# A change to a kernel

A Trainium2 kernel in raw Bass. Each change is traced through the code before it is run; then its result is given, and at the end why.

## The inputs

From the reference program:

~~~python
kernel_name = 'mk_flamingo_gated_d1_seqx_r4_9f9e9b'
~~~

The reference program's inputs, by name, type and shape:

~~~text
x: float32 [4, 1024, 256]
ctx_1024: float32 [4, 154, 256]
g_xattn: float32 [1]
g_ffn: float32 [1]
L0_xattn_Wq: float32 [256, 256]
L0_xattn_bq: float32 [256]
L0_xattn_Wk: float32 [256, 256]
L0_xattn_bk: float32 [256]
L0_xattn_Wv: float32 [256, 256]
L0_xattn_bv: float32 [256]
L0_xattn_Wo: float32 [256, 256]
L0_xattn_bo: float32 [256]
L0_ffn_W1: float32 [256, 1024]
L0_ffn_b1: float32 [1024]
L0_ffn_A1: float32 [3, 256, 8]
L0_ffn_B1: float32 [3, 8, 1024]
L0_ffn_R1: float32 [256, 3]
L0_ffn_W2: float32 [1024, 256]
L0_ffn_b2: float32 [256]
L0_ffn_A2: float32 [3, 1024, 8]
L0_ffn_B2: float32 [3, 8, 256]
L0_ffn_R2: float32 [1024, 3]
~~~

## The kernel

This version passes the check below. Parts that the changes do not touch are left out, as marked.

~~~python
from contextlib import ExitStack
import numpy as np
import concourse.bass as bass
from concourse import mybir
F32 = mybir.dt.float32
F32R = mybir.dt.float32r
ACT = mybir.ActivationFunctionType
ALU = mybir.AluOpType
AX = mybir.AxisListType
B, T, E, S, H = 4, 1024, 256, 154, 16
D = E // H
HID, NE, R = 1024, 3, 8
P = 128
CH = 512
UB = T // CH
TT = CH // P
FT = E // P
HT = HID // P
NG = H // 2
NQ = H // 4
SR = S - P
ZC = 28
NL = NE * R
W2N = E + ZC
HR = 64
KM = 6
LR = 96
# ... lines 28 to 31 left out
        self.sem, self.per = sem, per
    def at(self, n, k=None):
        return self.per * n + (self.per if k is None else k)
def build(nc, x, ctx_in, wq, wkv, wo, w1, w2, a1, lora, tables, turns, out):
    with ExitStack() as stack:
        def sb(name, shape, dt=F32):
            return stack.enter_context(nc.sbuf_tensor(name, shape, dt))
        def count(name, per):
            return Count(stack.enter_context(nc.semaphore(name)), per)
        x_ln = sb("x_ln", [P, TT, E])
        x1 = sb("x1", [P, 2, TT, E])
        xn = sb("xn", [P, TT, E])
        xT_hi = sb("xT_hi", [P, FT, CH], F32R)
        xT_lo = sb("xT_lo", [P, FT, CH], F32R)
# ... lines 46 to 50 left out
        qT = sb("qT", [P, NG, CH], F32R)
        max_t = sb("max_t", [P, TT, 2, H // 2], F32R)
        max_f = split[0:H // 2, NQ * 512:].rearrange("p (f t) -> p f t", f=2)
        probs = sb("probs", [P, 8, CH])
        probs_r = sb("probs_r", [P, NQ, CH])
        q_c, q_s = probs[:, 0:2, :], probs[:, 2:4, :]
        qh = probs[:, 4:6, :].bitcast(F32R)
        ql = q_c.bitcast(F32R)
# ... lines 59 to 61 left out
        wq_hi, wq_lo = (sb(f"wq_{n}", [P, FT, E], F32R) for n in ("hi", "lo"))
        wkv_sb = sb("wkv_sb", [P, FT, 2 * E])
        wo_hi, wo_lo = (sb(f"wo_{n}", [P, 2, E], F32R) for n in ("hi", "lo"))
        a1_sb = sb("a1_sb", [P, FT, 32])
        w1_hi, w1_lo = (sb(f"w1_{n}", [P, FT, HID], F32R) for n in ("hi", "lo"))
        w2_hi, w2_lo = (sb(f"w2_{n}", [P, HT, W2N], F32R) for n in ("hi", "lo"))
        lora_sb = sb("lora_sb", [LR, HID + E], F32R)
        km = sb("km", [P, NG, 2, S], F32R)
        kr = sb("kr", [P, NG * (P + 32)], F32R)
        v_sb = sb("v_sb", [P, H, 32])
        vr_sb = sb("vr_sb", [P, 4, 32])
# ... lines 73 to 78 stand in the diff
        turn = sb("turn", [P, UB, 2, CH])
        ident_r = sb("ident_r", [P, P], F32R)
# ... lines 81 to 86 left out
        half = sb("half", [P, TT])
        eps = sb("eps", [P, TT])
        pace = sb("pace", [P, 1])
        gate = sb("gate", [P, 2])
# ... lines 91 to 106 left out
        bv_b, bo_b = cols(E), cols(E)
        g_b, bk_c, bq_c = cols(2), cols(2), cols(2)
        psX = stack.enter_context(nc.psum_tensor("psX", [P, 4, CH], F32))
        psF = stack.enter_context(nc.psum_tensor("psF", [P, 3, CH], F32))
        psO = stack.enter_context(nc.psum_tensor("psO", [P, CH], F32))
# ... lines 112 to 133 left out
        tab_loaded = count("tab_loaded", 16)
# ... lines 135 to 138 left out
        w_lo = {n: count(f"{n}_lo", 1) for n in w_loaded}
        const_p = count("const_p", 1)
        const_v = count("const_v", 1)
        gate_ready = count("gate_ready", 1)
        gbo_ready = count("gbo_ready", 1)
        ln1_stat, ln1_agg = count("ln1_stat", TT), count("ln1_agg", TT)
        ln1_eps, ln1_rstd, ln1_out = count("ln1_eps", 1), count("ln1_rstd", 2), count("ln1_out", TT)
# ... lines 146 to 149 left out
        xT_ps, xT_lo_s = count("xT_ps", FT), count("xT_lo_s", FT)
        xT_hi_a, xT_hi_v = count("xT_hi_a", 1), count("xT_hi_v", 1)
        x2T_ps, x2T_hi_s, x2T_lo_s = count("x2T_ps", FT), count("x2T_hi_s", FT), count("x2T_lo_s", FT)
# ... lines 153 to 158 stand in the diff
        maxT_s, max_rows = ([count(f"{n}{f}", per) for f in range(2)] for n, per in (("maxT_s", 1), ("max_rows", 16)))
        sc_ps, sc_exp = count("sc_ps", 10), count("sc_exp", 10)
        pv_ps, pv_t = count("pv_ps", NQ), count("pv_t", NQ)
# ... lines 162 to 173 left out
        k_high_s, k_low_s = count("k_high_s", 1), count("k_low_s", 1)
        k_rows, kr_rows = count("k_rows", 192), count("kr_rows", 192)
# ... lines 176 to 178 left out
        out_d = out.rearrange("b (u p k) e -> b u p k e", u=UB, k=TT)
        q6, q7 = probs[:, 6, :], probs[:, 7, :]
# ... lines 181 to 188 stand in the diff
                  {"w1": (w1_hi, w1_lo), "wo": (wo_hi, wo_lo), "w2": (w2_hi, w2_lo),
                   "wq": (wq_hi, wq_lo)}.items()}
        halves["w2a"], halves["w2b"] = ([t[:, 0:n_w2] for t in halves["w2"]], [t[:, n_w2:] for t in halves["w2"]])
        halves["lora1"], halves["lora2"] = ([t, t[64:LR, :]] for t in (lora_sb[:, 0:HID], lora_sb[:, HID:HID + E]))
        def low_args(n):
            hi, lo = halves[n]
# ... lines 195 to 202 stand in the diff
            return (k_lo if t == 2 else k_hi)[HR * hh:HR * hh + HR, s, :].bitcast(F32)
        def km_dst(t, s, hh):
            return km[HR * hh + 2 * t + s:HR * hh + HR:8, :, hh, :].bitcast(F32)
        def rest_blocks(rows):
            return kr[rows, :].rearrange("p (g z) -> p g z", z=P + 32)[:, :, 0:SR]
        def kr_dst(t, s, hh):
            return rest_blocks(slice(HR * hh + 2 * t + s, HR * hh + HR, 8)).bitcast(F32)
        block = stack.enter_context(nc.Block())
        @block.sync
        def _(sp):
            sp.dma_start(x_ln[:, :, :], x_d[0, 0]).then_inc(x_loaded.sem, 16)
# ... lines 214 to 227 stand in the diff
                    sp.dma_start(q_dst(0, s), probs[:, 4 + s, :]).then_inc(q_rows.sem, 16)
                sp.dma_start(qT[KM::HR, :, :].bitcast(F32), zero[:, :].bitcast(F32)).then_inc(q_rows.sem, 16)
                for s in range(2):
                    sp.wait_ge(q_lo.sem, q_lo.at(c, s + 1))
                    sp.dma_start(q_dst(1, s), probs[:, s, :]).then_inc(q_rows.sem, 16)
            def rows_of_keys(b):
                if b:
# ... lines 235 to 241 stand in the diff
            def rows_of_rest_keys(b):
                if b == 0:
                    sp.wait_ge(kr_init.sem, 2)
                for t, s, hh in key_parts(range(3)):
                    sp.dma_start(kr_dst(t, s, hh), key_src(t, s, hh)[:, P:S]).then_inc(kr_rows.sem, 16)
            def rows_of_maxima(c):
                for f in range(2):
                    sp.wait_ge(maxT_s[f].sem, maxT_s[f].at(c))
                    sp.dma_start(qT[KM::HR, 4 * f:4 * f + 4, :].bitcast(F32),
# ... lines 251 to 260 stand in the diff
            rows_of_maxima(0)
            for c in range(1, B * UB):
                if c % 2 == 0:
                    rows_of_keys(c // 2)
                rows_of_queries(c)
# ... lines 266 to 269 left out
        def _(pool):
# ... lines 271 to 274 left out
            nc.gpsimd.memset(half[:, :], -0.5).then_inc(const_p.sem, 1)
# ... lines 276 to 283 left out
            def rstd(which, agg, eps_s, out_s, c):
# ... lines 285 to 292 left out
                nc.gpsimd.tensor_tensor(ln_b[:, which, :], ln_n[:, which, :], ln_r[:, which, :],
                                        ALU.mult).then_inc(out_s.sem, 1)
            def residual_base(b, u):
                pool.wait_ge(x1_loaded[u].sem, x1_loaded[u].at(b))
                for k in range(TT):
                    ins = nc.gpsimd.tensor_tensor(x1[:, u, k], x1[:, u, k], bo_b, ALU.add)
                ins.then_inc(xb_ready.sem, 1)
            def stage_low(n):
                pool.wait_ge(w_hi[n].sem, 1)
                nc.gpsimd.tensor_tensor(**low_args(n)).then_inc(w_lo[n].sem, 1)
            def step(b, u, first=False, last=False):
                c = 2 * b + u
                if not first:
                    rstd(1, ln2_agg, ln2_eps, ln2_rstd, c - 1)
# ... lines 307 to 323 stand in the diff
                step(b, 0)
                step(b, 1)
# ... lines 326 to 329 left out
        def _(act):
            def copy(out_ap, in_ap, **kw):
                return nc.scalar.activation(out_ap, in_ap, ACT.Copy, **kw)
            def stage_high(n):
                act.wait_ge(w_loaded[n].sem, 16)
                copy(halves[n][0], staged[n]).then_inc(w_hi[n].sem, 1)
            def heads_high(c, f2):
                act.wait_ge(o_back.sem, o_back.at(c, f2 + 1))
                copy(oT_hi[:, f2, :], o_t[:, f2, 1, :]).then_inc(o_hi.sem, 1)
# ... lines 339 to 341 left out
            def load(b, u, c):
                act.wait_ge(ln1_out.sem, ln1_out.at(c - 1))
                act.dma_start(x_ln[:, :, :], x_d[b, u]).then_inc(x_loaded.sem, 16)
            def reload(b, u, c, full):
# ... lines 346 to 353 stand in the diff
                act.dma_start(ctx_sb[:, 0, :], ctx_in[b, 0:P]).then_inc(ctx_loaded.sem, 16)
                act.dma_start(ctx_sb[0:SR, 1, :], ctx_in[b, P:S]).then_inc(ctx_loaded.sem, 16)
            def xT_high(c):
                act.wait_ge(xT_ps.sem, xT_ps.at(c, 1))
                copy(xT_hi[:, 0, :], psF[:, 1, :]).then_inc(xT_hi_a.sem, 1)
            def x2T_high(d, bank=2):
                for f in range(FT):
                    act.wait_ge(x2T_ps.sem, x2T_ps.at(d, f + 1))
                    copy(xT_hi[:, f, :], psX[:, bank + f, :]).then_inc(x2T_hi_s.sem, 1)
            def ctx_copy(b):
                act.wait_ge(ctxT_ps.sem, ctxT_ps.at(b))
                copy(ctxT[:, :, :], psF[:, 0, 0:2 * S].rearrange("p (f s) -> p f s", f=FT)).then_inc(ctxT_s.sem, 1)
# ... lines 366 to 372 left out
            def key_constants():
                act.wait_ge(const_p.sem, 2)
                one = [ident_0[:, HR * hh + KM:HR * hh + KM + 1].unsqueeze(2) for hh in range(2)]
                for hh in range(2):
                    copy(km[:, :, hh, :], one[hh].to_broadcast([P, NG, S])).then_inc(km_init.sem, 1)
                act.wait_ge(kr_zero.sem, 1)
                for hh in range(2):
                    rows = slice(HR * hh, HR * hh + HR)
                    copy(rest_blocks(rows), one[hh][rows].to_broadcast([HR, NG, SR])).then_inc(kr_init.sem, 1)
            def key_high(b):
                act.wait_ge(k_rot.sem, k_rot.at(b))
                copy(k_hi[:, :, :], k_c[:, :, :]).then_inc(k_high_s.sem, 1)
            def rows_of_keys(b):
                if b:
                    act.wait_ge(sc_ps.sem, sc_ps.at(2 * b - 1))
                act.wait_ge(km_init.sem, 2)
# ... lines 389 to 404 stand in the diff
                nc.scalar.activation(h_hi[:, m, :], hidden_bank(d, m), ACT.Relu).then_inc(w1_hi_s.sem, 1)
            def maxima_copy(c):
                act.wait_ge(maxT_ps.sem, maxT_ps.at(c, 1))
                copy(max_f[:, 0, :], psO[0:H // 2, :], scale=-1.0).then_inc(maxT_s[0].sem, 1)
# ... lines 409 to 412 left out
            def gate2_copy(e, pr):
                act.wait_ge(z2T_ps.sem, z2T_ps.at(e, pr + 1))
                copy(zT[:, 256 * pr:256 * pr + 256], psO[0:LR, 0:256]).then_inc(z2T_s.sem, 1)
# ... lines 416 to 418 left out
            def gate1_copy(d):
                act.wait_ge(z1T_ps.sem, z1T_ps.at(d))
                copy(zT[:, :], psO[0:LR, :]).then_inc(z1T_s.sem, 1)
            def step(b, u, first=False, second=False, last=False):
                c = 2 * b + u
                d, e = c - 1, c - 2
                full = not first and not second
                if full and not last:
# ... lines 427 to 433 stand in the diff
                    gate2_exp(e, 0)
                if full:
                    gate2_copy(e, 0)
                if not first:
                    normalise(1, x1[:, 1 - u], d, ln2_rstd, ln2_out_a, (xT_ps, c), range(2))
# ... lines 439 to 443 left out
                if not first:
                    gate1_exp(d)
                    gate1_copy(d)
                    for m in range(HT):
# ... lines 448 to 452 left out
                        if m == 5 and not last:
                            normalise(0, x_ln, c + 1, ln1_rstd, ln1_out, (x2T_ps, d))
# ... lines 455 to 469 stand in the diff
                        dst = probs_r[:, n:n + 2, :]
                    else:
# ... lines 472 to 477 stand in the diff
                        if u == 1:
                            ctx_copy(b + 1)
# ... lines 480 to 488 left out
                    heads_high(c, 1)
            act.dma_start(ctx_0[:, 0, :], ctx_in[0, 0:P]).then_inc(ctx_loaded.sem, 16)
# ... lines 491 to 505 stand in the diff
            for b in range(1, B - 1):
# ... lines 507 to 530 left out
        def _(dve):
# ... lines 532 to 560 left out
            def gates_weigh(v, e, n, i, K, e_done):
# ... lines 562 to 579 left out
                V.tensor_tensor(zs[:, K, 32:32 + NL], zg[:, K], zs[:, K, 0:NL].bitcast(F32),
                                ALU.subtract).then_inc(v.sem, 1)
            def residual(d, u):
                for j in range(2):
# ... lines 584 to 586 left out
                    V.scalar_tensor_tensor(out=x1[:, u, 2 * j:2 * j + 2, :],
                                           in0=psX[:, j, :].rearrange("p (k e) -> p k e", k=2),
                                           scalar=gate[:, 0:1], in1=x1[:, u, 2 * j:2 * j + 2, :],
                                           op0=ALU.mult, op1=ALU.add).then_inc(x1_s.sem, 1)
            def xT_split(c):
                dve.wait_ge(xT_ps.sem, xT_ps.at(c))
                V.tensor_copy(xT_hi[:, 1, :], psF[:, 2, :]).then_inc(xT_hi_v.sem, 1)
                for f, hi_s in ((1, xT_hi_v), (0, xT_hi_a)):
# ... lines 595 to 600 stand in the diff
                    V.tensor_tensor(xT_lo[:, f, :], psX[:, bank + f, :], xT_hi[:, f, :].bitcast(F32),
                                    ALU.subtract).then_inc(x2T_lo_s.sem, 1)
            def q_products(c, u):
                dve.wait_ge(turn_loaded.sem, turn_loaded.at(u))
                for s in range(2):
                    dve.wait_ge(q_ps.sem, q_ps.at(c, s + 1))
                    for dst, w in ((q_c, s), (q_s, 1 - s)):
                        V.scalar_tensor_tensor(out=dst[:, w, :], in0=q_bank(c, s), scalar=bq_c[:, s:s + 1],
                                               in1=turn[:, u, w ^ s, :], op0=ALU.add, op1=ALU.mult).then_inc(q_prod.sem, 1)
            def q_turn(c):
                dve.wait_ge(q_prod.sem, q_prod.at(c))
                for s, op in enumerate((ALU.subtract, ALU.add)):
                    V.tensor_tensor(q_c[:, s, :], q_c[:, s, :], q_s[:, s, :], op).then_inc(q_rot.sem, 1)
            def q_low(c, parts=range(2)):
                for s in parts:
                    dve.wait_ge(q_hi.sem, q_hi.at(c, s + 1))
                    V.tensor_tensor(ql[:, s, :], q_c[:, s, :], qh[:, s, :].bitcast(F32), ALU.subtract).then_inc(q_lo.sem, 1)
            def values_bias(b):
                dve.wait_ge(v_ps.sem, v_ps.at(b))
                V.tensor_tensor(v_sb[:, :, 0:D], psF[:, 2, 0:E].rearrange("p (h d) -> p h d", d=D),
                                bv_b.rearrange("p (h d) -> p h d", d=D), ALU.add).then_inc(v_evac.sem, 1)
                for j in range(4):
                    q = slice(32 * j, 32 * j + SR)
                    own = slice(4 * D * j, 4 * D * j + 4 * D)
                    V.tensor_tensor(vr_sb[q, :, 0:D],
                                    psF[q, 2, E:E + 4 * D].rearrange("p (j d) -> p j d", d=D),
                                    bv_b[q, own].rearrange("p (j d) -> p j d", d=D),
                                    ALU.add).then_inc(v_evac.sem, 1)
            def key_products(b):
                if b == 0:
                    dve.wait_ge(tab_loaded.sem, 16)
                dve.wait_ge(k_ps.sem, k_ps.at(b))
                for s in range(2):
                    for dst, w in ((k_c, s), (k_s, 1 - s)):
                        V.scalar_tensor_tensor(out=dst[:, w, :], in0=key_bank(b)[:, s, :], scalar=bk_c[:, s:s + 1],
                                               in1=turn_k[:, w ^ s, :], op0=ALU.add, op1=ALU.mult).then_inc(k_prod.sem, 1)
            def key_turn(b):
                dve.wait_ge(k_prod.sem, k_prod.at(b))
                for s, op in enumerate((ALU.subtract, ALU.add)):
                    V.tensor_tensor(k_c[:, s, :], k_c[:, s, :], k_s[:, s, :], op).then_inc(k_rot.sem, 1)
            def key_low(b):
                dve.wait_ge(k_high_s.sem, k_high_s.at(b))
                V.tensor_tensor(k_lo[:, :, :], k_c[:, :, :], k_hi[:, :, :].bitcast(F32), ALU.subtract).then_inc(k_low_s.sem, 1)
            def h_low(d, m):
                dve.wait_ge(w1_hi_s.sem, w1_hi_s.at(d, m + 1))
                V.scalar_tensor_tensor(out=h_lo[:, m, :], in0=hidden_bank(d, m), scalar=0.0,
# ... lines 647 to 653 stand in the diff
                                AX.X, ALU.max).then_inc(max_red.sem, 1)
            def copy_z2(d, k):
                n = (2, 3, 1, 4)[k] if d is LAST - 1 else (1, 2, 4, 3)[k] if d is LAST else k + 1
                dve.wait_ge(w2_ps.sem, w2_ps.at(d, n))
                z = psX[:, 2, 0:ZC] if d is LAST and k == 3 else out_bank(d, k)[:, E:W2N]
                V.tensor_copy(zc[:, k, 0:ZC], z).then_inc(g2_c.sem, 1)
            def gates2(d, pr):
                dve.wait_ge(g2_c.sem, g2_c.at(d, 3 if d is LAST - 1 and pr == 0 else 2 * pr + 2))
# ... lines 662 to 664 left out
            def finish(d, u, k):
                dve.wait_ge(y_ps.sem, y_ps.at(d, k + 1))
                V.scalar_tensor_tensor(out=x1[:, u, k, :], in0=out_bank(d, k)[:, 0:E], scalar=gate[:, 1:2],
                                       in1=x1[:, u, k, :], op0=ALU.mult, op1=ALU.add).then_inc(y_out.sem, 1)
# ... lines 669 to 683 left out
            def head_low(c, f2):
                dve.wait_ge(o_hi.sem, o_hi.at(c, f2 + 1))
                V.tensor_tensor(oT_lo[:, f2, :], o_t[:, f2, 1, :], oT_hi[:, f2, :].bitcast(F32),
                                ALU.subtract).then_inc(o_lo.sem, 1)
# ... lines 688 to 693 left out
            def gates1_weigh(d):
                gates_weigh(g1_v, g1_e, d, 1, slice(0, TT), g1_e.at(d))
# ... lines 696 to 699 left out
            def step(b, u, first=False, second=False, last=False):
                c = 2 * b + u
# ... lines 702 to 710 stand in the diff
                    head_blocks(d, 2)
                    head_blocks(d, 3)
                    head_norm(d, 1)
                    head_back(d, 1)
                    if second:
                        head_low(d, 1)
                        q_products(c, u)
                        q_turn(c)
                    else:
# ... lines 720 to 726 stand in the diff
                if full:
                    copy_z2(e, 0)
# ... lines 729 to 752 left out
                    gates2(e, 1)
                if first:
# ... lines 755 to 760 stand in the diff
                    if full:
                        finish(e, u, 2)
# ... lines 763 to 767 left out
                    for m in range(HT):
                        if m < HT - 1:
                            reduce_max(c, 2 * m + 3)
                        if m == HT - 2:
                            h_low(d, m - 1)
                            maxima_copy(c)
                        if m != HT - 3:
                            h_low(d, m)
                        if m < HT - 2:
                            reduce_max(c, 2 * m + 4)
# ... lines 778 to 784 stand in the diff
                head_blocks(c, 0)
                head_blocks(c, 1)
                head_norm(c, 0)
                head_back(c, 0)
                if u == 1 and not last:
                    key_low(b + 1)
                head_low(c, 0)
                if not last and not first:
                    q_products(c + 1, 1 - u)
# ... lines 794 to 796 left out
            dve.wait_ge(v_zero.sem, 1)
            V.memset(v_sb[:, :, DSEL:DSEL + 1], 1.0)
# ... lines 799 to 812 stand in the diff
                step(b, 0)
                step(b, 1)
# ... lines 815 to 851 left out
        def _(pe):
            mm = nc.tensor.matmul
            ident = ident_r[:, :].bitcast(F32)
            def tokens(k):
                return slice(P * k, P * k + P)
            def transpose_x(c, banks, src_s, ps, steady=False):
                pe.wait_ge(src_s.sem, src_s.at(c))
                for f in range(FT):
                    if steady:
                        pe.wait_ge(w1_lo_s.sem, w1_lo_s.at(c - 2, HT - 1 + f))
                    for k in range(TT):
                        ins = nc.tensor.transpose(banks[:, f, tokens(k)], xn[:, k, P * f:P * f + P], ident)
                    ins.then_inc(ps.sem, 1)
            def transpose_x2(d, bank=2):
                for n, k in enumerate((0, 2, 1, 3)):
                    done = ln2_out_v if k >= 2 else ln2_out_a
                    pe.wait_ge(done.sem, done.at(d, k % 2 + 1))
                    for f in range(FT):
                        ins = nc.tensor.transpose(psX[:, bank + f, tokens(k)], xn[:, k, P * f:P * f + P], ident)
                        if n == TT - 1:
                            ins.then_inc(x2T_ps.sem, 1)
            def ctx_transposed(b, src):
                pe.wait_ge(ctx_loaded.sem, ctx_loaded.at(b))
                for f in range(FT):
                    nc.tensor.transpose(psF[:, 0, S * f:S * f + P], src[:, 0, P * f:P * f + P], ident)
# ... lines 877 to 888 stand in the diff
                        for f in range(FT):
                            ins = mm(q_bank(c, s), w[:, f, P * s:P * s + P], a[:, f, :], start=n == 0, stop=n == 5)
                            n += 1
                    ins.then_inc(q_ps.sem, 1)
            def project_out(d, c, second):
                if c is not None and not second:
                    pe.wait_ge(q_prod.sem, q_prod.at(c))
                if second:
                    pe.wait_ge(w_lo["wo"].sem, 1)
                pe.wait_ge(o_hi.sem, o_hi.at(d))
                pe.wait_ge(o_lo.sem, o_lo.at(d))
                for k in range(TT):
                    o_ps = psX[:, k // 2, E * (k % 2):E * (k % 2) + E]
                    n = 0
                    for a, w in ((oT_hi, wo_hi), (oT_lo, wo_hi), (oT_hi, wo_lo)):
                        for f in range(2):
                            ins = mm(o_ps, a[:, f, tokens(k)], w[:, f, :], start=n == 0, stop=n == 5)
# ... lines 906 to 908 left out
            def project_k(b):
                pe.wait_ge(ctxT_s.sem, ctxT_s.at(b))
                for s in range(2):
                    for f in range(FT):
                        ins = mm(key_bank(b)[:, s, :], wkv_sb[:, f, P * s:P * s + P], ctxT[:, f, :],
# ... lines 914 to 944 left out
            def lora1_operand(d):
                pe.wait_ge(g1_v.sem, g1_v.at(d))
                o_ps = psO[0:LR, :].rearrange("r (j k p) -> r k j p", j=4, k=TT)
                for k in range(TT):
                    ins = nc.tensor.transpose(o_ps[:, k].bitcast(F32R), zs[:, k, :], ident_r[:, :])
                ins.then_inc(z1T_ps.sem, 1)
            def hidden_main(d, m, second=False, first=0, end=6):
# ... lines 952 to 963 left out
                ops = [(a, w, f) for a, w in ((xT_hi, w1_hi), (xT_lo, w1_hi), (xT_hi, w1_lo)) for f in range(FT)]
                for n in range(first, end):
                    a, w, f = ops[n]
                    mm(hidden_bank(d, m), w[:, f, P * m:P * m + P], a[:, f, :], start=n == 0, stop=False)
            def hidden_lora(d, m):
                if m == 0:
# ... lines 970 to 978 stand in the diff
                if i >= 2:
                    pe.wait_ge(max_red.sem, max_red.at(c, i - 1))
                for g in range(4 * half + 2 * j, 4 * half + 2 * j + 2):
                    ins = mm(psX[:, g % 4, 0:2 * S].rearrange("p (h s) -> p h s", h=2), qT[:, g, tokens(k)],
                             km[:, g, :, 0:S], start=True, stop=True)
                ins.then_inc(max_ps.sem, 1)
            def out_tile(d, k, m0=0, m1=HT):
# ... lines 986 to 990 left out
                cs = slice(0, E if k == 3 and d is LAST else W2N)
                for m in range(m0, m1):
# ... lines 993 to 995 left out
                    for i, (a, w) in enumerate(((h_hi, w2_hi), (h_lo, w2_hi), (h_hi, w2_lo))):
                        ins = mm(out_bank(d, k)[:, cs], a[:, m, tokens(k)], w[:, m, cs],
# ... lines 998 to 1000 left out
            def last_routes():
                for m in range(HT):
                    for i, (a, w) in enumerate(((h_hi, w2_hi), (h_lo, w2_hi), (h_hi, w2_lo))):
                        ins = mm(psX[:, 2, 0:ZC], a[:, m, tokens(3)], w[:, m, E:W2N],
                                 start=m == 0 and i == 0, stop=m == HT - 1 and i == 2)
                ins.then_inc(w2_ps.sem, 1)
            def lora2_operand(d, pr):
# ... lines 1008 to 1010 left out
                for j in range(2):
                    ins = nc.tensor.transpose(psO[0:LR, tokens(j)].bitcast(F32R), zs[:, 2 * pr + j, :], ident_r[:, :])
                ins.then_inc(z2T_ps.sem, 1)
            def out_lora(d, pr):
                pe.wait_ge(z2T_s.sem, z2T_s.at(d, pr + 1))
                for k in (2 * pr, 2 * pr + 1):
# ... lines 1017 to 1023 stand in the diff
                    pe.wait_ge(z1T_s.sem, z1T_s.at(c - 1))
                for k in range(TT):
                    ins = nc.tensor.transpose(psO[0:H // 2, tokens(k)].bitcast(F32R), max_t[:, k, half, :], ident_r[:, :])
                ins.then_inc(maxT_ps.sem, 1)
            def scores(c, i):
                if i < 2:
                    pe.wait_ge(max_red.sem, max_red.at(c, 15 + i))
# ... lines 1031 to 1037 left out
                if kind == "rest":
                    for k in range(4):
                        for hh in range(2):
                            rows = slice(HR * hh, HR * hh + HR)
                            o = (P + 32) * (2 * n + k) - 32 * k
                            ins = mm(psX[:, 2 * (1 - i % 2) + hh, :], kr[rows, o:o + P], qT[rows, 2 * n + k, :],
                                     start=k == 0, stop=k == 3)
                else:
                    for hh in range(2):
                        rows = slice(HR * hh, HR * hh + HR)
# ... lines 1048 to 1053 left out
            def values_rest(c, pair, first, last):
# ... lines 1055 to 1059 left out
                for block in range(4):
                    for r in (2 * pair, 2 * pair + 1):
                        j, rows = place(r, block), slice(32 * r, 32 * r + 32)
                        mm(pv_bank(r)[32 * j:32 * j + 32, :], vr_sb[rows, j, :], probs_r[rows, block, :],
                           start=pair == 1 or block >= 2, stop=pair == 0 and block < 2)
            def values(c, part, first=False):
# ... lines 1066 to 1070 left out
                for n in (2 * part, 2 * part + 1):
                    p = MAIN_PAIRS[n]
                    for hh in range(2):
                        r = p % 4
                        j = place(r, 2 * (p // 4) + hh)
                        ins = mm(pv_bank(r)[32 * j:32 * j + 32, :], v_sb[:, 4 * r + j, :], probs[:, 2 * (n % 4) + hh, :],
                                 start=part == 0, stop=part > 0)
                ins.then_inc(pv_ps.sem, 1)
            def step(b, u, first=False, second=False, last=False):
                c = 2 * b + u
# ... lines 1081 to 1087 stand in the diff
                    pe.wait_ge(pv_t.sem, pv_t.at(d, 2))
                    out_tile(e, 0)
# ... lines 1090 to 1095 left out
                if full:
                    lora2_operand(e, 0)
                    out_tile(e, 2, 0, HT // 2)
                    out_lora(e, 0)
                    out_tile(e, 2, HT // 2, HT)
                    out_tile(e, 3, 0, HT - 2)
# ... lines 1102 to 1108 stand in the diff
                        pe.wait_ge(q_prod.sem, q_prod.at(c))
                    transpose_x2(d)
                    if full:
                        out_tile(e, 3, HT - 2, HT)
# ... lines 1113 to 1170 left out
                if last:
                    out_tile(LAST - 1, 2, 5, 8)
# ... lines 1173 to 1187 stand in the diff
                step(b, 0)
                step(b, 1)
# ... lines 1190 to 1227 left out
MAIN_PAIRS = (0, 1, 4, 5, 2, 3, 6, 7)
LAST = B * UB - 1
# ... lines 1230 to 1260 left out
    wq = i["L0_xattn_Wq"].T[:, perm_q].reshape(FT, P, E).transpose(1, 0, 2).reshape(P, -1)
    wkv = _np.concatenate([i["L0_xattn_Wk"].T[:, perm_q], i["L0_xattn_Wv"].T[:, perm_v]], 1)
    wo = i["L0_xattn_Wo"].T[perm_v].reshape(2, 2, 4, D, E).transpose(2, 1, 3, 0, 4).reshape(P, -1)
    w1 = i["L0_ffn_W1"].reshape(FT, P, HID).transpose(1, 0, 2).reshape(P, -1)
# ... lines 1265 to 1272 left out
    lo = _np.concatenate([i["L0_ffn_B1"].reshape(NL, HID), i["L0_ffn_B2"].reshape(NL, E)], 1)
# ... lines 1274 to 1280 left out
    rows = _np.concatenate([i["L0_xattn_bv"][perm_v], i["L0_xattn_bo"], i["g_xattn"], i["g_ffn"]])
# ... lines 1282 to 1292 left out
~~~

## The check

Each version is built for the chip and then run in the instruction-level simulator with its race detector on. The run must end, and the outputs must be finite and agree with the reference within bounds. A version can fail by a data race, a semaphore race, a deadlock, NaN or inf, wrong values, a read of memory that it has not written, or a refusal by the build. The simulator fills memory that was never written with NaN and refuses most reads of bytes that still belong to an earlier tile.

## Change 1, to the kernel above

~~~diff
--- before.py
+++ after.py
@@ -73,6 +73,7 @@
         k_c, k_s = sb("k_c", [P, 2, S]), sb("k_s", [P, 2, S])
         k_hi, k_lo = sb("k_hi", [P, 2, S], F32R), sb("k_lo", [P, 2, S], F32R)
         zero = sb("zero", [2 * NG, CH], F32R)
+        w2_raw = sb("w2_raw", [P, (HT - 1) * W2N])
         ctx_sb = sb("ctx_sb", [P, 2, E])
         ctxT = sb("ctxT", [P, FT, S])
         tab = sb("tab", [P, tables.shape[1]])
@@ -153,6 +154,9 @@
         q_ps, q_prod, q_rot = count("q_ps", 2), count("q_prod", 4), count("q_rot", 2)
         q_zero = count("q_zero", 1)
         q_hi, q_lo, q_rows = count("q_hi", 2), count("q_lo", 2), count("q_rows", 112)
+        fx_ps, fx_hi_a, fx_hi_v, fx_lo = (count(f"fx_{n}", per) for n, per in (("ps", FT), ("hi_a", 1), ("hi_v", 1), ("lo", FT)))
+        fq_ps, fq_prod, fq_rot = count("fq_ps", 2), count("fq_prod", 4), count("fq_rot", 2)
+        fq_hi, fq_lo, fq_rows = count("fq_hi", 2), count("fq_lo", 2), count("fq_rows", 96)
         turn_loaded = count("turn_loaded", 16)
         max_ps, max_red = count("max_ps", TT * NG // 2), count("max_red", TT * NG // 2)
         maxT_ps = count("maxT_ps", 2)
@@ -181,8 +185,8 @@
         flat_h = heads_t[:, :, :, :].rearrange("p a b c -> p (a b c)")
         x1_0, x1_1 = (x1[:, u, :, :].rearrange("p k e -> p (k e)") for u in range(UB))
         n_w2 = (HT - 1) * W2N
-        staged = {"wq": q6, "wo": x1_1[:, 0:2 * E], "w1": flat_h, "w2a": flat_h[:, 0:n_w2],
-                  "w2b": q6[:, 0:W2N], "lora1": x1_0[0:LR, :], "lora2": q7[0:LR, 256:256 + E]}
+        staged = {"wq": q6, "wo": x1_1[:, 0:2 * E], "w1": flat_h, "w2a": w2_raw[:, :],
+                  "w2b": x1_1[:, 2 * E:2 * E + W2N], "lora1": x1_0[0:LR, :], "lora2": q7[0:LR, 256:256 + E]}
         ident_0 = q7[:, 128:256]
         ctx_0 = probs_r[:, 3, :].rearrange("p (a e) -> p a e", a=2)
         halves = {n: [t[:, :, :].rearrange("p a b -> p (a b)") for t in pair] for n, pair in
@@ -195,8 +199,16 @@
             if n in ("lora1", "lora2"):
                 return dict(out=lo, in0=staged[n][64:LR, :], in1=hi[64:LR, :].bitcast(F32), op=ALU.subtract)
             return dict(out=lo, in0=staged[n], in1=hi.bitcast(F32), op=ALU.subtract)
-        def q_dst(t, s):
-            return qT[2 * t + s::8, :, :].bitcast(F32)
+        def q_dst(t, s, cs=slice(0, CH)):
+            return qT[2 * t + s::8, :, cs].bitcast(F32)
+        def part(h):
+            return slice(CH // 2 * h, CH // 2 * h + CH // 2)
+        def first_xT(h, f):
+            return psX[:, 2 + f, 0:CH // 2] if h else psF[:, 1 + f, 0:CH // 2]
+        def max_unit(c, i):
+            if c == 0:
+                return i % 8 // 4, 2 * (i // 8) + i % 4 // 2, 1 - i % 2
+            return i // 8, i % 8 // 2, 1 - i % 2
         def key_parts(terms):
             return [(t, s, hh) for t in terms for s in range(2) for hh in range(2)]
         def key_src(t, s, hh):
@@ -214,14 +226,21 @@
             def stage(n, src):
                 sp.dma_start(staged[n], src).then_inc(w_loaded[n].sem, 16)
             sp.dma_start(wkv_sb[:, :, :], wkv.rearrange("(f p) n -> p f n", p=P)).then_inc(wkv_loaded.sem, 16)
+            stage("wq", wq)
             sp.dma_start(tab[:, :], tables).then_inc(tab_loaded.sem, 16)
-            stage("wq", wq)
             sp.dma_start(turn[:, 0], turns[0]).then_inc(turn_loaded.sem, 16)
             stage("w1", w1)
             stage("wo", wo)
             sp.dma_start(a1_sb[:, :, :], a1.rearrange("p (f z) -> p f z", f=FT)).then_inc(a1_loaded.sem, 16)
             stage("lora1", lora[:, 0:HID])
             stage("lora2", lora[:, HID:HID + E])
+            def first_rows(h, hi, lo, rows):
+                for s in range(2):
+                    sp.wait_ge(hi.sem, s + 1)
+                    sp.dma_start(q_dst(0, s, part(h)), probs[:, 4 + s, part(h)]).then_inc(rows.sem, 16)
+                for s in range(2):
+                    sp.wait_ge(lo.sem, s + 1)
+                    sp.dma_start(q_dst(1, s, part(h)), probs[:, s, part(h)]).then_inc(rows.sem, 16)
             def rows_of_queries(c):
                 for s in range(2):
                     sp.wait_ge(q_hi.sem, q_hi.at(c, s + 1))
@@ -235,7 +254,7 @@
                     sp.wait_ge(sc_ps.sem, sc_ps.at(2 * b - 1))
                 else:
                     sp.wait_ge(km_init.sem, 2)
-                for t, s, hh in key_parts((0, 2)):
+                for t, s, hh in key_parts((0, 2))[0:8 if b else 6]:
                     done = k_low_s if t == 2 else k_high_s
                     sp.wait_ge(done.sem, done.at(b))
                     sp.dma_start(km_dst(t, s, hh), key_src(t, s, hh)).then_inc(k_rows.sem, 16)
@@ -251,10 +270,9 @@
                                  max_f[:, f, :].bitcast(F32)).then_inc(max_rows[f].sem, 16)
             rows_of_keys(0)
             sp.wait_ge(q_zero.sem, 1)
-            rows_of_queries(0)
-            sp.wait_ge(w_lo["w1"].sem, 1)
+            first_rows(0, fq_hi, fq_lo, fq_rows)
+            first_rows(1, q_hi, q_lo, q_rows)
             stage("w2a", w2[:, 0:n_w2])
-            sp.wait_ge(w_lo["wq"].sem, 1)
             stage("w2b", w2[:, n_w2:n_w2 + W2N])
             sp.dma_start(turn[:, 1], turns[1]).then_inc(turn_loaded.sem, 16)
             rows_of_rest_keys(0)
@@ -307,17 +325,17 @@
                 if not last:
                     rstd(0, ln1_agg, ln1_eps, ln1_rstd, c + 1)
                 if first:
-                    for n in ("wo", "lora1", "lora2"):
+                    pool.wait_ge(q_lo.sem, q_lo.at(0))
+                    for n in ("w1", "wo", "lora1", "lora2"):
                         stage_low(n)
                         pool.wait_ge(w_lo[n].sem, 1)
                     stage_low("w2a")
                     stage_low("w2b")
+                    pool.wait_ge(gbo_ready.sem, 1)
                 residual_base(b, u)
             rstd(0, ln1_agg, ln1_eps, ln1_rstd, 0)
             nc.gpsimd.memset(zero[:, :].bitcast(F32), 0.0)
             nc.gpsimd.memset(qT[:, :, :].bitcast(F32), 0.0).then_inc(q_zero.sem, 1)
-            stage_low("w1")
-            pool.wait_ge(gbo_ready.sem, 1)
             step(0, 0, first=True)
             step(0, 1)
             for b in range(1, B - 1):
@@ -346,8 +364,8 @@
                 if full:
                     act.wait_ge(stored.sem, stored.at(c - 2))
                 else:
-                    n = "wo" if u else "lora1"
-                    act.wait_ge(w_lo[n].sem, 1)
+                    for n in ("wo", "w2b") if u else ("lora1",):
+                        act.wait_ge(w_lo[n].sem, 1)
                 act.dma_start(x1[:, u], x_d[b, u]).then_inc(x1_loaded[u].sem, 16)
             def load_ctx(b):
                 act.wait_ge(ctxT_ps.sem, ctxT_ps.at(b - 1))
@@ -389,16 +407,28 @@
                 act.wait_ge(k_high_s.sem, k_high_s.at(b))
                 for t, s, hh in key_parts((1,)):
                     act.dma_start(km_dst(t, s, hh), key_src(t, s, hh)).then_inc(k_rows.sem, 16)
-            def q_high(c, first):
-                if not first:
-                    act.wait_ge(pv_ps.sem, pv_ps.at(c - 1))
+                if b == 0:
+                    act.wait_ge(k_low_s.sem, 1)
+                    for t, s, hh in key_parts((2,))[2:4]:
+                        act.dma_start(km_dst(t, s, hh), key_src(t, s, hh)).then_inc(k_rows.sem, 16)
+            def first_xT_high(h, ps, done):
+                act.wait_ge(ps.sem, 1)
+                copy(xT_hi[:, 0, part(h)], first_xT(h, 0)).then_inc(done.sem, 1)
+            def first_q_high(h, rot, done, rows):
+                for s in range(2):
+                    act.wait_ge(rot.sem, s + 1)
+                    copy(qh[:, s, part(h)], q_c[:, s, part(h)]).then_inc(done.sem, 1)
+                act.wait_ge(q_zero.sem, 1)
+                for s in range(2):
+                    act.wait_ge(done.sem, s + 1)
+                    act.dma_start(q_dst(2, s, part(h)), probs[:, 4 + s, part(h)]).then_inc(rows.sem, 16)
+            def q_high(c):
+                act.wait_ge(pv_ps.sem, pv_ps.at(c - 1))
                 for s in range(2):
                     act.wait_ge(q_rot.sem, q_rot.at(c, s + 1))
                     copy(qh[:, s, :], q_c[:, s, :]).then_inc(q_hi.sem, 1)
                 for s in range(2):
                     act.wait_ge(q_hi.sem, q_hi.at(c, s + 1))
-                    if first and s == 0:
-                        act.wait_ge(q_zero.sem, 1)
                     act.dma_start(q_dst(2, s), probs[:, 4 + s, :]).then_inc(q_rows.sem, 16)
             def relu(d, m):
                 act.wait_ge(w1_ps.sem, w1_ps.at(d, m + 1))
@@ -427,7 +457,11 @@
                     load(b + u, 1 - u, c + 1)
                 if second:
                     heads_high(d, 1)
-                q_high(c, first)
+                if first:
+                    first_q_high(0, fq_rot, fq_hi, fq_rows)
+                    first_q_high(1, q_rot, q_hi, q_rows)
+                else:
+                    q_high(c)
                 if not first and not second:
                     heads_high(d, 1)
                 if full:
@@ -455,15 +489,14 @@
                         if m == 4 and u == 1 and not last:
                             load_ctx(b + 1)
                 else:
-                    for n in ("wo", "lora1", "lora2"):
+                    for n in ("w1", "wo", "lora1", "lora2"):
                         stage_high(n)
                     normalise(0, x_ln, c + 1, ln1_rstd, ln1_out, (xT_ps, c))
+                    act.wait_ge(tab_loaded.sem, 16)
+                    nc.scalar.activation(gate[:, :], g_b, ACT.Tanh).then_inc(gate_ready.sem, 1)
                     for n in ("w2a", "w2b"):
                         stage_high(n)
                     maxima_copy(c)
-                if first:
-                    for n in ("w2b", "lora2"):
-                        act.wait_ge(w_lo[n].sem, 1)
                 for i, (kind, n) in enumerate(SCORE_STEPS):
                     act.wait_ge(sc_ps.sem, sc_ps.at(c, i + 1))
                     if kind == "rest":
@@ -472,6 +505,8 @@
                         dst = probs[:, n % 8:n % 8 + 2, :]
                         if n >= 8:
                             act.wait_ge(pv_ps.sem, pv_ps.at(c, n // 4 - 1))
+                        elif first and n == 6:
+                            act.wait_ge(w_lo["lora2"].sem, 1)
                     nc.scalar.activation(dst, psX[:, 2 * (1 - i % 2):2 * (1 - i % 2) + 2, :], ACT.Exp).then_inc(sc_exp.sem, 1)
                     if i == 2 and not last:
                         xT_high(c + 1)
@@ -491,15 +526,13 @@
             act.dma_start(ctx_0[0:SR, 1, :], ctx_in[0, P:S]).then_inc(ctx_loaded.sem, 16)
             key_constants()
             ctx_copy(0)
+            stage_high("wq")
             normalise(0, x_ln, 0, ln1_rstd, ln1_out, None)
+            first_xT_high(0, fx_ps, fx_hi_a)
             load(0, 1, 1)
-            stage_high("wq")
+            first_xT_high(1, xT_ps, xT_hi_a)
             key_high(0)
-            xT_high(0)
-            act.wait_ge(tab_loaded.sem, 16)
-            nc.scalar.activation(gate[:, :], g_b, ACT.Tanh).then_inc(gate_ready.sem, 1)
             rows_of_keys(0)
-            stage_high("w1")
             step(0, 0, first=True)
             load(1, 0, 2)
             step(0, 1, second=True)
@@ -595,6 +628,29 @@
                     dve.wait_ge(hi_s.sem, hi_s.at(c))
                     V.tensor_tensor(xT_lo[:, f, :], psF[:, 1 + f, :], xT_hi[:, f, :].bitcast(F32),
                                     ALU.subtract).then_inc(xT_lo_s.sem, 1)
+            def first_xT_split(h, ps, hi_a, hi_v, lo):
+                dve.wait_ge(ps.sem, 2)
+                V.tensor_copy(xT_hi[:, 1, part(h)], first_xT(h, 1)).then_inc(hi_v.sem, 1)
+                for f, hi_s in ((1, hi_v), (0, hi_a)):
+                    dve.wait_ge(hi_s.sem, 1)
+                    V.tensor_tensor(xT_lo[:, f, part(h)], first_xT(h, f), xT_hi[:, f, part(h)].bitcast(F32),
+                                    ALU.subtract).then_inc(lo.sem, 1)
+            def first_products(h, s, ps, prod):
+                dve.wait_ge(turn_loaded.sem, turn_loaded.at(0))
+                dve.wait_ge(ps.sem, s + 1)
+                for dst, w in ((q_c, s), (q_s, 1 - s)):
+                    V.scalar_tensor_tensor(out=dst[:, w, part(h)], in0=psX[:, 2 * h + s, 0:CH // 2],
+                                           scalar=bq_c[:, s:s + 1], in1=turn[:, 0, w ^ s, part(h)],
+                                           op0=ALU.add, op1=ALU.mult).then_inc(prod.sem, 1)
+            def first_turn(h, prod, rot):
+                dve.wait_ge(prod.sem, 4)
+                for s, op in enumerate((ALU.subtract, ALU.add)):
+                    V.tensor_tensor(q_c[:, s, part(h)], q_c[:, s, part(h)], q_s[:, s, part(h)], op).then_inc(rot.sem, 1)
+            def first_low(h, hi, lo):
+                for s in range(2):
+                    dve.wait_ge(hi.sem, s + 1)
+                    V.tensor_tensor(ql[:, s, part(h)], q_c[:, s, part(h)], qh[:, s, part(h)].bitcast(F32),
+                                    ALU.subtract).then_inc(lo.sem, 1)
             def x2T_low(d, bank=2):
                 for f in range(FT):
                     dve.wait_ge(x2T_hi_s.sem, x2T_hi_s.at(d, f + 1))
@@ -647,7 +703,7 @@
                                        in1=h_hi[:, m, :].bitcast(F32), op0=ALU.max,
                                        op1=ALU.subtract).then_inc(w1_lo_s.sem, 1)
             def reduce_max(c, i):
-                half, k, j = i // 8, i % 8 // 2, 1 - i % 2
+                half, k, j = max_unit(c, i)
                 dve.wait_ge(max_ps.sem, max_ps.at(c, i + 1))
                 V.tensor_reduce(max_t[:, k, half, :].rearrange("p (h g) -> p g h", h=2)[:, 2 * j:2 * j + 2, :],
                                 psX[:, 2 * j:2 * j + 2, 0:2 * S].rearrange("p g (h s) -> p g h s", h=2),
@@ -702,9 +758,14 @@
                 d, e = c - 1, c - 2
                 full = not first and not second
                 if first:
-                    q_products(c, u)
-                    q_turn(c)
-                    q_low(c)
+                    first_products(0, 0, fq_ps, fq_prod)
+                    first_products(0, 1, fq_ps, fq_prod)
+                    first_turn(0, fq_prod, fq_rot)
+                    first_products(1, 0, q_ps, q_prod)
+                    first_low(0, fq_hi, fq_lo)
+                    first_products(1, 1, q_ps, q_prod)
+                    first_turn(1, q_prod, q_rot)
+                    first_low(1, q_hi, q_lo)
                 else:
                     if not second:
                         q_turn(c)
@@ -720,7 +781,7 @@
                         q_low(c, (0,))
                         head_low(d, 1)
                         q_low(c, (1,))
-                if u == 0:
+                if u == 0 and not first:
                     values_bias(b)
                 if first:
                     ln1_stats(c + 1)
@@ -755,6 +816,9 @@
                     for i in range(16):
                         reduce_max(c, i)
                     maxima_copy(c)
+                    values_bias(b)
+                    dve.wait_ge(gate_ready.sem, 1)
+                    V.tensor_scalar(bo_b, bo_b, gate[:, 0:1], None, ALU.mult).then_inc(gbo_ready.sem, 1)
                 else:
                     gates1_shift(d)
                     reduce_max(c, 0)
@@ -778,7 +842,7 @@
                 if not last:
                     xT_split(c + 1)
                 if first:
-                    dve.wait_ge(w_lo["w2a"].sem, 1)
+                    dve.wait_ge(w_lo["w1"].sem, 1)
                 if u == 1 and not last:
                     key_products(b + 1)
                     key_turn(b + 1)
@@ -799,14 +863,13 @@
             for j in range(4):
                 ins = V.memset(vr_sb[32 * j:32 * j + SR, :, DSEL:DSEL + 1], 1.0)
             ins.then_inc(const_v.sem, 1)
-            key_products(0)
-            key_turn(0)
-            key_low(0)
             dve.wait_ge(w_hi["wq"].sem, 1)
             V.tensor_tensor(**low_args("wq")).then_inc(w_lo["wq"].sem, 1)
-            xT_split(0)
-            dve.wait_ge(gate_ready.sem, 1)
-            V.tensor_scalar(bo_b, bo_b, gate[:, 0:1], None, ALU.mult).then_inc(gbo_ready.sem, 1)
+            key_products(0)
+            first_xT_split(0, fx_ps, fx_hi_a, fx_hi_v, fx_lo)
+            key_turn(0)
+            first_xT_split(1, xT_ps, xT_hi_a, xT_hi_v, xT_lo_s)
+            key_low(0)
             step(0, 0, first=True)
             step(0, 1, second=True)
             for b in range(1, B - 1):
@@ -877,12 +940,30 @@
                     ins = nc.tensor.transpose(psF[:, 0, S * f + P:S * f + S], src[0:SR, 1, P * f:P * f + P],
                                               ident[0:SR, 0:SR])
                 ins.then_inc(ctxT_ps.sem, 1)
-            def project_q(c, first):
+            def first_transposes(h, ps):
+                pe.wait_ge(ln1_out.sem, ln1_out.at(0, 2 * h + 2))
+                for f in range(FT):
+                    for k in range(2):
+                        ins = nc.tensor.transpose(first_xT(h, f)[:, tokens(k)], xn[:, 2 * h + k, P * f:P * f + P], ident)
+                    ins.then_inc(ps.sem, 1)
+            def first_project_q(h, hi_a, hi_v, lo, ps):
+                pe.wait_ge(hi_a.sem, 1)
+                pe.wait_ge(hi_v.sem, 1)
+                pe.wait_ge(w_lo["wq"].sem, 1)
+                for s in range(2):
+                    n = 0
+                    for a, w in ((xT_hi, wq_hi), (xT_hi, wq_lo), (xT_lo, wq_hi)):
+                        if a is xT_lo and s == 0:
+                            pe.wait_ge(lo.sem, 2)
+                        for f in range(FT):
+                            ins = mm(psX[:, 2 * h + s, 0:CH // 2], w[:, f, P * s:P * s + P], a[:, f, part(h)],
+                                     start=n == 0, stop=n == 5)
+                            n += 1
+                    ins.then_inc(ps.sem, 1)
+            def project_q(c):
                 pe.wait_ge(xT_hi_a.sem, xT_hi_a.at(c))
                 pe.wait_ge(xT_hi_v.sem, xT_hi_v.at(c))
                 pe.wait_ge(xT_lo_s.sem, xT_lo_s.at(c))
-                if first:
-                    pe.wait_ge(w_lo["wq"].sem, 1)
                 for s in range(2):
                     n = 0
                     for a, w in ((xT_hi, wq_hi), (xT_lo, wq_hi), (xT_hi, wq_lo)):
@@ -970,9 +1051,13 @@
                     pe.wait_ge(z1T_s.sem, z1T_s.at(d))
                 mm(hidden_bank(d, m), lora_sb[:, P * m:P * m + P], zT[:, :], start=False, stop=True).then_inc(w1_ps.sem, 1)
             def max_scores(c, i):
-                half, k, j = i // 8, i % 8 // 2, 1 - i % 2
+                half, k, j = max_unit(c, i)
+                if i == 0 and c == 0:
+                    pe.wait_ge(q_prod.sem, q_prod.at(0))
+                    pe.wait_ge(fq_rows.sem, 96)
+                elif i == (0 if c else 8):
+                    pe.wait_ge(q_rows.sem, q_rows.at(c, 96))
                 if i == 0:
-                    pe.wait_ge(q_rows.sem, q_rows.at(c))
                     pe.wait_ge(k_rows.sem, k_rows.at(c // 2))
                 if i == 1 and c:
                     pe.wait_ge(g1_v.sem, g1_v.at(c - 1, 1))
@@ -1017,7 +1102,7 @@
                     mm(out_bank(d, k)[:, 0:E], zT[:, tokens(k)], lora_sb[:, HID:HID + E], start=False, stop=True,
                        skip_group_check=True).then_inc(y_ps.sem, 1)
             def max_transposed(c, half, first):
-                pe.wait_ge(max_red.sem, max_red.at(c, 8 * half + 8))
+                pe.wait_ge(max_red.sem, max_red.at(c, 16 if half else 12 if first else 8))
                 if half:
                     pe.wait_ge(maxT_s[0].sem, maxT_s[0].at(c))
                 elif not first:
@@ -1081,7 +1166,8 @@
                 d, e = c - 1, c - 2
                 full = not first and not second
                 if first:
-                    project_q(c, first)
+                    first_project_q(0, fx_hi_a, fx_hi_v, fx_lo, fq_ps)
+                    first_project_q(1, xT_hi_a, xT_hi_v, xT_lo_s, q_ps)
                 if u == 0:
                     project_v(b)
                 if full:
@@ -1102,7 +1188,7 @@
                 if first:
                     for i in range(16):
                         max_scores(c, i)
-                        if i == 9:
+                        if i == 13:
                             max_transposed(c, 0, first)
                 else:
                     if second:
@@ -1173,15 +1259,16 @@
                 values(c, 2)
                 if not last and not first:
                     pe.wait_ge(sc_exp.sem, sc_exp.at(c, 9))
-                    project_q(c + 1, False)
+                    project_q(c + 1)
                 values(c, 3)
                 if first:
-                    project_q(c + 1, False)
+                    project_q(c + 1)
             pe.wait_ge(const_v.sem, 1)
             ctx_transposed(0, ctx_0)
             pe.wait_ge(wkv_loaded.sem, 16)
             project_k(0)
-            transpose_x(0, psF[:, 1:3, :], ln1_out, xT_ps)
+            first_transposes(0, fx_ps)
+            first_transposes(1, xT_ps)
             step(0, 0, first=True)
             step(0, 1, second=True)
             for b in range(1, B - 1):
~~~

### Trace

1. The diff in its order:
   - `w2_raw` is added. w2a is staged there, and w2b in `x1_1[:, 2E:2E+W2N]`.
   - Counters `fx_*` and `fq_*` are added for a first half of chunk 0.
   - `q_dst` gains a column slice. `part(h)`, `first_xT(h, f)` and `max_unit` appear. `first_xT` gives psF banks 1 and 2, or psX banks 2 and 3.
   - SP: wq is staged before `tab`. `first_rows` replaces `rows_of_queries(0)`. SP issues 6 of its 8 key parts at b=0. The waits before w2a and w2b are gone.
   - Pool: w1's low part moves into `step`, behind `q_lo`. The `gbo_ready` wait moves to just before `residual_base`.
   - ACT: `reload` waits for wo and w2b. Two key parts are added, as are `first_xT_high` and `first_q_high`. The gate Tanh moves. A lora2 wait guards probs 6 and 7.
   - DVE: `first_xT_split`, `first_products`, `first_turn` and `first_low` are added. `values_bias(0)` and the gate product move after the maxima. The w2a wait becomes w1.
   - PE: `first_transposes` and `first_project_q` are added. The waits in `max_scores` and the `max_transposed` threshold change.

2. Staging. `n_w2` is 7 * 284 = 1988 floats, so `w2_raw` holds exactly w2a, 7952 bytes a partition. w2b covers columns 512 to 795 of the 1024 in `x1_1`, and wo covers 0 to 511, so they are disjoint. Does the x1 load for u=1 overwrite w2b? `for n in ("wo", "w2b") if u` makes ACT wait for both low parts, which read the staged bytes, so the overwrite is ordered. The allocation total cannot be formed from the printed lines.

3. Key rows. `key_parts((0, 2))` has 8 entries, and `[0:6]` takes the four of t=0 and the two of t=2 with s=0. ACT issues the four of t=1 and then `key_parts((2,))[2:4]`, the two with s=1. That is 12 transfers of 16, or 192, which matches `count("k_rows", 192)`. ACT's added pair waits for `k_low_s >= 1`, and DVE reaches `key_low(0)` once ACT has issued `key_high(0)`, which comes earlier on ACT. No cycle arises.

4. Query rows. Each half gets 2 + 2 + 2 transfers, which is 96. `fq_rows` ends at 96. `q_rows` ends at 96 for c=0, since the zero-row transfer is absent. Is row KM still zero? Pool's memset of all of qT precedes `q_zero`, and both queues wait for that. For c=1 the total is 96 + 112 = 208, and `q_rows.at(1, 96)` is 112 + 96 = 208. For c=7 it is 96 + 784 = 880 on both sides. The count stays exact on every trip.

5. Maxima. With c=0, i=0..3 gives half 0 and k=0, then k=0, then k=1, then k=1. i=4..7 gives half 1 with the same k. i=8..11 is half 0 with k=2,3, and i=12..15 is half 1. Half 0 is complete after 12 reductions, as the threshold 12 says. It is called at i=13, and `max_scores` at i=13 has waited for reduction 12 already, so it cannot stall. Units with k=2,3 start at i=8, where the wait for `q_rows` 96 stands.

6. Startup queues. ACT runs wq high, normalise, `first_xT_high(0)`, the load, `first_xT_high(1)`, then `key_high(0)`. DVE runs wq low, key products, split 0, key turn, split 1, key low. PE transposes both halves and then projects. Each wait points to an entry reachable earlier on another queue, so there is no deadlock here.

7. PSUM use of the first half. Split 0 reads psF banks 1 and 2. `first_project_q(0, ...)` writes `psX[:, 2 * h + s, 0:CH // 2]`, which is banks 0 and 1. They do not overlap. The definition of `key_bank` is left out, so its relation to psX banks stays open and is not used.

8. PSUM use of the second half. `first_xT(1, f)` is `psX[:, 2 + f, 0:CH // 2]`: bank 2 for f=0, bank 3 for f=1, columns 0 to 255. `first_project_q(1, ...)` writes `psX[:, 2 * h + s, 0:CH // 2]`: bank 2 for s=0, bank 3 for s=1, the same columns. The projection therefore overwrites its own transposed input. Have all readers finished by then?

9. Readers of bank 2 are:
   - ACT's `copy(xT_hi[:, 0, part(h)], first_xT(h, 0))`, which increments `xT_hi_a`.
   - DVE's second subtraction in `for f, hi_s in ((1, hi_v), (0, hi_a))`, with in0 `first_xT(1, 0)`, which brings `xT_lo_s` from 1 to 2.

   Readers of bank 3 are DVE's `tensor_copy`, which increments `xT_hi_v`, and the first subtraction, which brings `xT_lo_s` to 1.

10. PE with h=1 waits for `xT_hi_a >= 1`, `xT_hi_v >= 1` and `w_lo["wq"] >= 1`. Then s=0 begins with `(xT_hi, wq_hi)`, n=0 and `start=True`, writing bank 2. Four matmuls, two for each of the first two operand pairs, go into bank 2 before `if a is xT_lo and s == 0: pe.wait_ge(lo.sem, 2)`. The ACT read is covered by `xT_hi_a`, and the bank 3 writes at s=1 come after the `lo` wait. The DVE subtraction from bank 2 is covered only by `xT_lo_s >= 2`, which PE has not yet awaited.

11. Does an earlier PE wait cover it? `first_project_q(0)` waits for `fx_lo >= 2`, produced by split 0, which DVE issues before split 1. The wq low part is earlier still. `xT_hi_v` is incremented by the `tensor_copy` that DVE issues before both subtractions. No PE wait before the first bank 2 matmul names anything at or after the f=0 subtraction. In the other direction, DVE's `dve.wait_ge(hi_s.sem, 1)` concerns the ACT copy and holds nothing on PE. The pair is unordered.

12. Meaning of that overlap. The Trainium skill's PSUM page says that TensorE writing and VectorE reading one bank and quadrant together raises a collision and must be guarded by a semaphore. If PE is ahead, the subtraction also reads partial query sums in place of the transposed x, giving a wrong low part. In time, PE leaves the half 0 matmuls possibly long before DVE passes `key_turn(0)`, and once `xT_hi_v` fires, two subtractions remain while PE needs nothing more. The overlap is thus likely in practice as well as unordered.

13. Remaining places. probs 6 held wq, whose low part precedes the query projection. The lora2 bytes in probs 7 are guarded by `w_lo["lora2"]` before n=6. The products of half 1 read banks 2 and 3 behind `q_ps`, and `max_scores(0, 0)` waits for `q_prod.at(0)`, 4, before reusing psX. With DVE in order, half 0's products are also covered. The gate product waits for Tanh, and Pool waits for `gbo_ready` before using `bo_b`.

14. The counts, startup order and staging hold as far as printed. The bank 2 pair, the second-half matmul with `start=True` against DVE's low subtraction of f=0, has no ordering on any schedule and occurs early, before any output. The expected first failure is a data race in PSUM. Wrong values would only be its consequence.

Verdict before the run: it fails with a data race (chance of passing: 4 in 100).

### Result

The version failed with a data race.

~~~text
PsumBankConflict: PSUM bank conflict (core 0): PE WRITE(psX) and the earlier DVE READ(psX) both use PSUM bank 2, partitions 0-31, and nothing orders them: the earlier instruction is DVE instruction #28 and engine PE is only synchronized with DVE instructions through #26.
Prior Instruction I-1326 : DVE TensorTensor wait:S[xT_hi_a]>=1 out=[dt.float32r@xT_lo_set+256:[[1024, 128], [1, 256]]] in=[dt.float32@psX_set+1024:[[2048, 128], [1, 256]], dt.float32@xT_hi_set+256:[[1024, 128], [1, 256]]] op=AluOpType.subtract  update:S[xT_lo_s]++1
Current Instruction I-2987 :  PE Matmult wait:S[wq_lo]>=1 out=[dt.float32@psX_set+1024:[[2048, 128], [1, 256]]] in=[dt.float32r@xT_hi_set+256:[[1024, 128], [1, 256]], dt.float32r@wq_hi_set:[[512, 128], [1, 128]]] start_tensor_calc=True stop_tensor_calc=False tile_size=(128, 128) tile_position=(0, 0) 
~~~

## Trying a fix

Steps 8 to 11 found it: DVE #28 is the f=0 subtraction that raises `xT_lo_s` to 2, and PE knows DVE only through #26, the `xT_hi_v` copy. For h=1 the `lo` wait must precede the first bank 2 matmul; h=0 projects into other banks.

~~~diff
--- before.py
+++ after.py
@@ -954,5 +954,5 @@
                     n = 0
                     for a, w in ((xT_hi, wq_hi), (xT_hi, wq_lo), (xT_lo, wq_hi)):
-                        if a is xT_lo and s == 0:
+                        if s == 0 and n == (0 if h else 4):
                             pe.wait_ge(lo.sem, 2)
                         for f in range(FT):
~~~

With h=1 PE now waits for both subtractions before n=0, so every reader of the transposed x in banks 2 and 3 is done. With h=0 the wait stays at n=4. DVE's split 1 needs only its own work, `xT_ps` and `xT_hi_a`, all issued without this projection, so no cycle arises. The main risk is a fault hidden behind this one: `values_bias(0)` now comes late, and the waits before psF bank 2 is reused are left out. Chance of passing: 77 in 100.

The patched version passed the check.

The run confirms the cure: PE now starts the second half's projection only after the last low subtraction, and no fault stood behind it in the simulator; the patched version was not run on a chip. The forecast's risk about `values_bias(0)` rested on left-out lines and did not show. The four matmuls into bank 2 can no longer overlap DVE's subtractions; their missing order with the bank 2 subtraction was the fault itself. The h=0 wait stays where it was.

## Why change 1 failed

The deciding rule comes from the Trainium skill's PSUM page: accesses by two engines to one bank and quadrant need an order between them. Before the change `transpose_x(0, psF[:, 1:3, :], ln1_out, xT_ps)` kept the transposed input in psF, and `project_q` awaited `xT_lo_s.at(c)` ahead of its first matmul. On a chip the same page reports an error and wrong reads for such a collision; even without an exact overlap the subtraction could read query sums.

The trace in hindsight. The forecast of a data race was right, and steps 8 to 11 decided it. Step 7 left `key_bank` open because its definition is not printed, and step 2 left the allocation total open; the patched version passing the check settles both as far as that check goes. The same pass supports the counts of steps 3 to 5 and the startup order of step 6. Step 12's "likely in practice" about timing is a guess that no run measured.

To carry over. When a change lets a matmul write a PSUM bank that other engines read, as here the bank of its own transposed input, check that the first matmul into that bank and quadrant is ordered after every one of those reads, not merely the matmul that consumes a reader's result.
